# A change to a kernel

A Trainium2 kernel in raw Bass. Each change is traced through the code before it is run; then its result is given, and at the end why.

## The inputs

From the reference program:

~~~python
kernel_name = 'mk_audio_tower_d2_tok_audfeat1024_r4_c1dc9d'
~~~

The reference program's inputs, by name, type and shape:

~~~text
x: float32 [8, 512, 375]
L0_tok_W: float32 [64, 256]
L0_tok_b: float32 [256]
L0_tok_alpha: float32 [1]
L0_attn_W_in: float32 [3072, 256]
L0_attn_b_in: float32 [3072]
L0_attn_W_out: float32 [256, 1024]
L0_attn_b_out: float32 [256]
L0_ffn_gate_w: float32 [16, 256]
L0_ffn_gate_bias: float32 [16]
L0_ffn_w1: float32 [16, 128, 256]
L0_ffn_w2: float32 [16, 256, 128]
L0_ffn_w3: float32 [16, 128, 256]
L0_ffn_ws1: float32 [128, 256]
L0_ffn_ws2: float32 [256, 128]
L0_ffn_ws3: float32 [128, 256]
L1_attn_Wq: float32 [256, 256]
L1_attn_Wk: float32 [256, 256]
L1_attn_Wv: float32 [256, 256]
L1_attn_Wbeta: float32 [256, 16]
L1_attn_b_beta: float32 [16]
L1_attn_Wo: float32 [256, 256]
L1_attn_b_o: float32 [256]
L1_attn_ln_g: float32 [256]
L1_attn_ln_b: float32 [256]
L1_ffn_gate_W: float32 [8, 256]
L1_ffn_w1_e: float32 [8, 256, 1024]
L1_ffn_w3_e: float32 [8, 256, 1024]
L1_ffn_w2_e: float32 [8, 1024, 256]
L1_ffn_w1_s: float32 [8, 256, 128]
L1_ffn_w3_s: float32 [8, 256, 128]
L1_ffn_w2_s: float32 [8, 128, 256]
~~~

## The kernel

This version passes the check below. Parts that the changes do not touch are left out, as marked.

~~~python
import numpy as np
import concourse.bass as bass
from concourse import mybir
from contextlib import ExitStack
F32 = mybir.dt.float32
ALU = mybir.AluOpType
ACT = mybir.ActivationFunctionType
AX = mybir.AxisListType
B, L, N = 8, 512, 375
D, DK = 256, 64
P = 125
TB = N // P
TT = B * TB
LC = L // 128
DC = D // 128
# ... lines 16 to 18 left out
E0, F0 = 16, 128
E1, F1 = 8, 1024
# ... lines 21 to 27 left out
SLOTS0 = (TOPK0 * B * N + E0 * (SR0 - 1)) // SR0
SLOTS = (TOPK1 * B * N + E1 * (SR - 1)) // SR
MOST0, MOST1 = -(-B * N // SR0), -(-B * N // SR)
LAG = 5
RING = 6
TURNS0 = -(-SLOTS0 // RING)
EXPERT_BITS = 4
assert E0 <= 2 ** EXPERT_BITS and EXPERT_BITS * RING <= 24
W0 = 4 * F0 + D
RW = D + 1
FIRST, REST = (0, 1), tuple(range(2, FC1))
NOWHERE = 1 << 24
EPS = 1e-5
SCALE = HD ** -0.5
MASKED = -1e30
BIG = 3e38
PRIMED = dict(tok_free=3, xt_ready=1, turned=1, stage_copied=2, xt_ready5=1, turned5=1, stage_copied5=1,
              pj_read=2, rope_ready=2, masked=2, exped=2, ptT_ready=1, o_normed=1, po_added=2,
              hid0_ready=2, y0_added=2, rowsT0_ready=2, unit0_made=2, unitT0_ready=2, result0_copied=2,
              u_made=2, vs_ready=1, beta_ready=1, scanned=2, scan_out=1, l1_added=1,
              hid1_ready=2, y1_added=2, shid_ready=2, xsT_ready=2, ysb_ready=4)
def wait_apart(eng, sem, value, unused):
    eng.wait_ge(sem, value)
    eng.sem_inc(unused, 1)
class Count:
    def __init__(self, eng, sem):
        self.eng, self.sem, self.n = eng, sem, 0
    def __call__(self, ins):
        ins.then_inc(self.sem, 1)
        self.n += 1
        self.eng.wait_ge(self.sem, self.n)
class Unit:
    def __init__(self, b, hp, par):
        self.b, self.hp, self.par = b, hp, par
        self.u = b * HP + hp
def build(nc, x, dct, tok_w, tok_b, tok_alpha, w_in, b_in, w_out, b_out, sincos, mask, ident_in,
          gate0_w, gate0_b, ffn0_w, l1_w, l1_wk, l1_b_beta, l1_wo, l1_rows, gate1_w, ffn1_w, earlier,
          route_rows0, digits, route_rows, dest_in, empty_row, out):
    ctx = ExitStack()
    with ctx:
        def sb(name, shape):
            return ctx.enter_context(nc.sbuf_tensor(name, shape, F32))
# ... lines 70 to 75 stand in the diff
        ident = sb("ident", [128, 128])
        stage = sb("norm_stage", [P, 2, TB, D])
        stats, mean_var, deviation, inverse = (
            [sb(f"{name}{i}", [P, TB, *dims]) for i in range(2)]
            for name, dims in (("stats", [6]), ("mean_var", [2]), ("std", []), ("inverse_std", [])))
        stats4 = sb("own_stats", [P, TB, 6])
        mean_var4 = sb("own_mean_var", [P, TB, 2])
        deviation4 = sb("own_std", [P, TB])
        inverse4 = sb("own_inverse_std", [P, TB])
        eps = sb("eps", [P, 1])
        alpha = sb("alpha", [P, 1])
        alpha_b = sb("alpha_b", [P, D])
        bout_rows = sb("bout_rows", [P, D])
        l1rows = sb("l1_rows", [P, 3, D])
        one = sb("weight_one", [P, 1])
        gate_k0 = sb("gate_of_choice0", [P, TOPK0, TT])
        pos_k0 = ctx.enter_context(nc.sbuf_tensor("row_of_choice0", [P, TOPK0, TT], mybir.dt.uint32))
        place0 = ctx.enter_context(nc.sbuf_tensor("place0", [SR0, RING], mybir.dt.uint32))
        slot_experts0 = ctx.enter_context(nc.sbuf_tensor("slot_experts0", [1, TURNS0], mybir.dt.int32))
        half_shared = sb("shared_weight", [P, 1])
        gate_k = sb("gate_of_choice", [P, TOPK1, TT])
        pos_k = ctx.enter_context(nc.sbuf_tensor("row_of_choice", [P, TOPK1, TT], mybir.dt.uint32))
        place = ctx.enter_context(nc.sbuf_tensor("place", [128, 2, 2], mybir.dt.uint32))
        slot_expert = ctx.enter_context(nc.sbuf_tensor("slot_expert", [1, SLOTS], mybir.dt.int32))
        dest = ctx.enter_context(nc.sbuf_tensor("dest", [P, TOPK0, TT], mybir.dt.int32))
        xs0_dram = nc.dram_tensor("expert_rows0", [SLOTS0 * SR0, RW], F32, kind="Internal").ap()
        ys0_dram = nc.dram_tensor("expert_results0", [TOPK0 * B * N, D], F32, kind="Internal").ap()
        xs_dram = nc.dram_tensor("expert_rows", [SLOTS * SR, RW], F32, kind="Internal").ap()
        ys_dram = nc.dram_tensor("expert_results", [TOPK1 * B * N, D], F32, kind="Internal").ap()
        g0w = sb("gate0_w", [128, DC, E0])
        g1w = sb("gate1_w", [128, DC, E1])
        g0b = sb("gate0_b", [P, E0])
        small = sb("small", [P, 6, TT * E0])
        AR = 22900
        arena = sb("arena", [128, AR])
        class Arena:
            def __init__(self):
# ... lines 113 to 170 left out
        on = xn_flat[:, HP * UW:HP * UW + 2 * TB * 128].rearrange("p (i t h d) -> p i t h d", i=2, t=TB, h=2)
        a = Arena()
        w0_shared = a.take(128, W0)
        hid = a.take(128, 2, GN)
        sg = a.take(128, 2, GN)
        routed0_at = a.at
        cmpA = a.take(P, TT, E0, E0)
        turn_number = a.take(1, TURNS0)
        digits0 = a.take(P, RING)
        R0 = Router(a, E0, TOPK0, TURNS0 * RING, MOST0, SR0, gate_k0, pos_k0, slot_experts0,
                    (bank[1][0:P, 0:TT * E0], bank[2][0:P, 0:TT * E0]))
        a = Arena()
        a.at = routed0_at
        w0 = a.take(128, E0, W0)
        rows0 = a.take(SR0, RING, RW)
        rowsT0 = a.take(128, 2, DC, SR0)
        silu0 = a.take(SR0, 2, F0)
        unit0 = a.take(SR0, 2, F0)
        unitT0 = a.take(128, 2, SR0)
        result0 = a.take(SR0, RING, D)
        a = Arena()
        l1w = a.take(128, DC, 4, D)
        lraw = a.take(128, DC, 2 * D + H1)
        lwo = a.take(128, DC, D)
        hsum = a.take(128, DC, 2, H1)
        bbeta = a.take(128, DC)
        behind = 2 * 3 * DC * F1
        assert a.at <= behind // 2
        a.at = behind
        back0 = a.take(P, TOPK0, TB, D)
        vsb = a.take(128, 2, N)
        bet = a.take(128, 2, N)
        uu = a.take(128, 2, N)
        ss = a.take(128, 2, N)
        oo = a.take(128, DC, N)
        ztmp = a.take(P, TB, D)
# ... lines 207 to 213 stand in the diff
        fw = a.take(128, 2, 3 * DC * F1)
        fhid = a.take(128, 2, FC1, GN)
        fsg = a.take(128, 2, GN)
        a = Arena()
        a.take(128, 2, 3 * DC * F1)
        shid = a.take(128, 2, FC1, SR)
        ssg = a.take(128, 2, SR)
        xs = a.take(128, 2, 2, RW)
        xsT = a.take(128, 2, DC, SR)
        ysb = a.take(128, 2, 2, D)
        a = Arena()
        back = a.take(P, TOPK1, TT, D)
        oT = sb("heads_T", [128, 2, N])
        S = {}
        def s(name):
            if name not in S:
                S[name] = sem(name)
            return S[name]
        phase_done = s("phase_done")
        block = ctx.enter_context(nc.Block())
        def norm_sem(name, k):
            return s(name) if k < 3 else s(name + "5")
        def in_norm(name, k, n):
            return norm_sem(name, k), (k * B if k < 3 else 0) + n
        def barrier(eng, k):
            eng.drain().then_inc(phase_done, 1)
            eng.wait_ge(phase_done, 5 * k)
        def tile_of(buf, g):
            return buf[:, bass.ds(g, 1), 0:D].rearrange("p o d -> p (o d)")
        def walk_batches(step, eng):
            step(0, None, 0)
            with eng.Fori(0, B // 2 - 1) as bb:
                step(2 * bb + 1, 2 * bb, 1)
                step(2 * bb + 2, 2 * bb + 1, 0)
            step(B - 1, B - 2, 1)
            step(None, B - 1, 0)
        def walk_lagged(step, eng):
            def run(b):
                step(*[b - d if not isinstance(b, int) or 0 <= b - d < B else None for d in range(LAG + 1)])
            for b in range(LAG):
                run(b)
            with eng.Fori(LAG, B) as b:
                run(b)
            for b in range(B, B + LAG):
                run(b)
        def walk_slots0(eng, step):
            def run(m, i):
                near = []
                for d in (2, 1, 0, -1):
                    turn = m + (i + d) // RING
                    n = RING * turn + (i + d) % RING
                    near.append((n, (i + d) % RING, turn) if not isinstance(n, int) or 0 <= n < SLOTS0 else None)
# ... lines 266 to 274 left out
        def walk_units(eng, step):
            def run(b, hp, par):
                near = []
                for d in (2, 1, 0, -1, -2):
                    ub, uh = b, hp + d
                    if isinstance(hp, int):
                        ub, uh = (b - 1, uh + HP) if uh < 0 else (b + 1, uh - HP) if uh >= HP else (b, uh)
                    there = not isinstance(ub, int) or 0 <= ub < B
                    near.append(Unit(ub, uh, (par + d) % 2) if there else None)
# ... lines 284 to 295 left out
            with eng.Fori(1, B - 1) as b:
                batch(b)
            batch(B - 1)
            run(B - 1, HP, 0)
            run(B - 1, HP + 1, 1)
        @block.sync
        def _(sp):
# ... lines 303 to 314 left out
            with sp.Fori(1, B // 2) as bb:
# ... lines 316 to 326 left out
            sp.dma_start(g0w[:, :, :], gate0_w).then_inc(s("load_rows"), 16)
            sp.dma_start(g1w[:, :, :], gate1_w).then_inc(s("load_rows"), 16)
# ... lines 329 to 336 left out
            sp.dma_start(w0_shared, ffn0_w[E0]).then_inc(s("w0_shared"), 16)
            barrier(sp, 3)
            sp.dma_start(w0, ffn0_w[0:E0].rearrange("e p n -> p e n")).then_inc(s("w0_ready"), 16)
# ... lines 340 to 366 left out
            with sp.Fori(1, B) as b:
                wait_apart(sp, s("summed0"), b, s("unused"))
                load_back0(b)
            sp.dma_start(fw[:, 1], ffn1_w[E1]).then_inc(s("w1_shared"), 16)
# ... lines 371 to 374 left out
            def slot_weights(slot, i, first=False):
                e = sp.value_load(slot_expert[0:1, bass.ds(slot, 1)], min_val=0, max_val=E1 - 1)
# ... lines 377 to 398 left out
                    sp.wait_ge(s("place_ready"), slot - 1)
                    slot_rows(slot, i)
                    slot_weights(slot, i)
            sp.wait_ge(s("slot_turned"), SLOTS - 2)
            sp.wait_ge(s("place_ready"), SLOTS - 2)
            slot_rows(SLOTS - 1, 0)
            slot_weights(SLOTS - 1, 0)
            for i in range(2):
                n = (SLOTS + 1 - i) // 2
                for a_ in range(2):
                    sp.wait_ge(s(f"y_sent{i}{a_}"), 16 * n)
            barrier(sp, 8)
            yv = ys_dram.rearrange("(k t p) d -> p k t d", k=TOPK1, p=P)
            for q in range(4):
                for k in range(TOPK1):
                    sp.dma_start(back[:, k, q * 6:(q + 1) * 6, :], yv[:, k, q * 6:(q + 1) * 6, :])\
                        .then_inc(s(f"back{q}"), 16)
            ov = out.rearrange("(t p) d -> p t d", p=P)
            for q in range(4):
                sp.wait_ge(s("summed"), q + 1)
                sp.dma_start(ov[:, q * 6:(q + 1) * 6, :], Hs[:, q * 6:(q + 1) * 6, :]).then_inc(s("stored"), 16)
            sp.wait_ge(s("stored"), 64)
        @block.tensor
        def _(pe):
            def turn_batch(k, b, i):
                pe.wait_ge(*in_norm("stage_ready", k, b + 1))
                pe.wait_ge(*in_norm("xt_ready", k, b + 1))
                for c in range(DC):
                    for t in range(TB):
                        m = pe.transpose(bank[4 + c][:, t * P:(t + 1) * P], stage[:, i, t, c * 128:(c + 1) * 128],
                                         ident[0:P, 0:P])
                m.then_inc(norm_sem("turned", k), 1)
            def turn_normed(k, source=None):
                def step(b, before, i):
                    if b is not None and source:
                        source(b, i)
# ... lines 435 to 446 stand in the diff
                              start=True, stop=True)
            m.then_inc(s("cw_made"), 1)
            pe.wait_ge(s("cw_ready"), 1)
            def transform(b, i):
                pe.wait_ge(s(f"x_ready{i}"), b * 8 + (16 - 8 * i))
                for t in range(TB):
                    pe.wait_ge(s("tok_free"), b * TB + t + 1)
                    for c in range(LC):
                        m = pe.matmul(bank[t][0:P, 0:D], xbuf[:, i, c, t * P:(t + 1) * P], cw[:, c, :],
                                      start=(c == 0), stop=(c == LC - 1))
                    m.then_inc(s("tok_made"), 1)
            turn_normed(0, transform)
            barrier(pe, 1)
            pe.wait_ge(s("load_attn"), 80)
            def project(w, t):
                pe.wait_ge(s("xtb_ready"), w.b * TB + t + 1)
                pe.wait_ge(s("pj_read"), w.u * TB + t + 1)
                for c in range(DC):
                    m = pe.matmul(bank[(w.par + t) % 2][0:P, 0:UW], xtb[:, c, t * P:(t + 1) * P],
                                  win[:, c, bass.ds(w.hp * UW, UW)], start=(c == 0), stop=(c == DC - 1))
                m.then_inc(s("pj_made"), 1)
            def turn_qk(w, before):
                pe.wait_ge(s("rope_ready"), (w.u + 1) * TB + 2)
                if before:
                    pe.wait_ge(s("oT_ready"), before.u + 1)
                for k in range(2):
                    for t in range(TB):
                        m = pe.transpose(bank[2 + k][:, t * P:(t + 1) * P],
                                         rk[:, w.par, t, 2 * k:2 * k + 2, :].rearrange("p a b -> p (a b)"),
                                         ident[0:P, 0:P])
                m.then_inc(s("qk_turned"), 1)
            def scores(w, g):
                h, qt = g // TB, g % TB
                pe.wait_ge(s("qkT_ready"), w.u + 1)
                pe.wait_ge(s("masked"), w.u * 6 + g + 1)
                pe.matmul(bank[4 + g % 2][0:P, 0:(qt + 1) * P], qT[:, w.par, h, qt * P:(qt + 1) * P],
                          kT[:, w.par, 0:(qt + 1) * P], start=True, stop=True).then_inc(s("scored"), 1)
# ... lines 484 to 509 left out
            def project_out(w, ahead, bk, tiles):
# ... lines 511 to 513 left out
                for j, t in enumerate(tiles):
                    m = pe.matmul(bank[bk][0:P, j * D:(j + 1) * D], oT[:, w.par, t * P:(t + 1) * P],
                                  wout[:, bass.ds(w.hp, 1), :].rearrange("p o d -> p (o d)"), start=True, stop=True)
                m.then_inc(s("po_made"), 1)
            def attend(w2, w1, w, l1, l2):
                for g in range(6):
                    if l1:
                        turn_probs(l1, g)
                    if w:
                        scores(w, g)
# ... lines 524 to 528 left out
                        turn_heads(l2)
                    if w1 and g == 3:
                        turn_qk(w1, l2)
                    if l2 and g == 4:
                        project_out(l2, w1, 3, (0, 1))
                    if l2 and g == 5:
                        project_out(l2, w1, 2, (2,))
                if l1:
                    weigh(l1, 5)
            walk_units(pe, attend)
            barrier(pe, 2)
            def feed_forward(k, fc, i, w1_at, w3_at, w2_at, hidden, between=None):
                def group_pair(gg, between=None):
                    for j in range(2):
                        for f in range(fc):
                            n = (2 * gg + j) * fc + f
                            r = f % 2 if fc > 1 else j
                            pe.wait_ge(s(f"hid{k}_ready"), n + 1)
                            for w, bk, name in ((w1_at, 0, "up"), (w3_at, 2, "side")):
                                for c in range(DC):
                                    m = pe.matmul(bank[bk + r][:, 0:GN], w(i, c, f),
                                                  XT[:, c, bass.ds((2 * gg + j) * GN, GN)],
                                                  start=(c == 0), stop=(c == DC - 1))
                                m.then_inc(s(f"{name}{k}_made"), 1)
                        if between and j == 0:
                            between()
                    for j in range(2):
                        group = 2 * gg + j
                        pe.wait_ge(s(f"hid{k}_ready"), (group + 1) * fc + 2)
                        for h in range(GT // 2):
                            pe.wait_ge(s(f"y{k}_added"), 2 * group + h + 1)
                            for t in range(2):
                                for f in range(fc):
                                    m = pe.matmul(bank[4 + h][0:P, t * D:(t + 1) * D],
                                                  hidden(j, f)[:, (2 * h + t) * P:(2 * h + t + 1) * P], w2_at(i, f),
                                                  start=(f == 0), stop=(f == fc - 1))
                            m.then_inc(s(f"y{k}_ready"), 1)
# ... lines 566 to 575 stand in the diff
                for counts, w in zip(R.counts, (R.earlier, R.ones)):
                    m = pe.matmul(counts, w, R.any.rearrange("p t e -> p (t e)"), start=True, stop=True)
                m.then_inc(s("counted"), 1)
            count_chosen(0, R0)
            barrier(pe, 3)
            w0s = w0_shared[:, 0:4 * F0].rearrange("p (w c n) -> p w c n", w=2, c=DC)
            def w0_1(i, c, f):
                return w0s[:, 0, c, :]
            def w0_3(i, c, f):
                return w0s[:, 1, c, :]
            def w0_2(i, f):
                return w0_shared[:, 4 * F0:W0]
            def hid0(j, f):
                return hid[:, j, :]
            pe.wait_ge(s("w0_shared"), 16)
            feed_forward(0, 1, 0, w0_1, w0_3, w0_2, hid0)
            barrier(pe, 4)
            turns_at_hand = {}
            def expert_of(slot, fresh):
                n, i, turn = slot
                if fresh:
                    turns_at_hand[0] = pe.value_load(slot_experts0[0:1, bass.ds(turn, 1)], min_val=0,
                                                     max_val=2 ** (EXPERT_BITS * RING) - 1)
                return (turns_at_hand[0] >> (EXPERT_BITS * i)) & (2 ** EXPERT_BITS - 1)
            def slot0(n2, n1, n0, l1):
                down_expert = up_expert = None
                if l1:
                    down_expert = expert_of(l1, l1[1] == RING - 1 or isinstance(l1[0], int) and l1[0] == SLOTS0 - 1)
                if n1:
                    up_expert = expert_of(n1, n1[1] in (0, 1))
                if n2:
                    n, i, turn = n2
                    pe.wait_ge(s(f"rows0_ready{i}"), 16 * turn + 16)
                    pe.wait_ge(s("rowsT0_ready"), n + 1)
                    for c in range(DC):
                        m = pe.transpose(bank[i % 2][:, c * SR0:(c + 1) * SR0], rows0[:, i, c * 128:(c + 1) * 128],
                                         ident[:, :])
                    m.then_inc(s("rows0_turned"), 1)
                if n1:
                    n, i, turn = n1
                    pe.wait_ge(s("rowsT0_ready"), n + 3)
                    pe.wait_ge(s("unit0_made"), n + 1)
                    for c in range(DC):
                        m = pe.matmul(bank[2 + i % 2][0:SR0, 0:2 * F0].rearrange("p (w n) -> p w n", w=2),
                                      rowsT0[:, i % 2, c, :],
                                      w0[:, bass.ds(up_expert, 1), 0:4 * F0].rearrange("p o (w c n) -> p (o w) c n", w=2, c=DC)
                                      [:, :, c, :], start=(c == 0), stop=(c == DC - 1))
                    m.then_inc(s("up0_slot"), 1)
                if n0:
                    n, i, turn = n0
                    pe.wait_ge(s("unit0_made"), n + 3)
                    pe.wait_ge(s("unitT0_ready"), n + 1)
                    pe.transpose(bank[4 + i % 2][:, 0:SR0], unit0[:, i % 2, :], ident[:, :])\
                        .then_inc(s("unit0_turned"), 1)
                if l1:
                    n, i, turn = l1
                    pe.wait_ge(s("unitT0_ready"), n + 3)
                    pe.wait_ge(s("result0_copied"), n + 1)
                    pe.matmul(bank[6 + i % 2][0:SR0, 0:D], unitT0[:, i % 2, :],
                              w0[:, bass.ds(down_expert, 1), 4 * F0:W0].rearrange("p o n -> p (o n)"), start=True, stop=True)\
                        .then_inc(s("result0_made"), 1)
            pe.wait_ge(s("w0_ready"), 16)
            walk_slots0(pe, slot0)
            barrier(pe, 5)
            def products(b, c, qs):
                for q in qs:
                    pe.wait_ge(s(("u_made", "vs_ready", "beta_ready", "scan_out")[q]), DC * b + c + (2 if q == 0 else 1))
                    for kc in range(DC):
# ... lines 644 to 649 stand in the diff
                        pe.wait_ge(s("l1w_ready"), 1)
                    pe.wait_ge(s("xt_ready"), 2 * B + b2 + 2)
                    products(b2, 0, (0, 1))
                if b3 is not None:
                    pe.wait_ge(s("scan_out"), DC * b3 + DC + 1)
                    pe.wait_ge(s("l1_added"), b3 + 1)
                    for t in range(TB):
                        for c in range(DC):
                            m = pe.matmul(bank[6 + t // 2][0:P, t % 2 * D:(t % 2 + 1) * D], oo[:, c, t * P:(t + 1) * P],
                                          lwo[:, c, :], start=(c == 0), stop=(c == DC - 1))
                    m.then_inc(s("l1_out"), 1)
                if b2 is not None:
                    products(b2, 0, (2, 3))
                if b5 is not None:
                    pe.wait_ge(s("xt_ready"), 2 * B + (B if b1 is None else b1) + 1)
                    turn_batch(3, b5, 1)
                if b2 is not None:
                    products(b2, 1, (0, 1))
                if b1 is not None:
                    if b5 is not None:
                        pe.wait_ge(s("xt_ready5"), b5 + 2)
# ... lines 671 to 680 stand in the diff
            def w1_1(i, c, f):
                return f13[:, i, 0, c, f * 128:(f + 1) * 128]
            def w1_3(i, c, f):
                return f13[:, i, 1, c, f * 128:(f + 1) * 128]
            def w1_2(i, f):
                return f2[:, i, f, :]
            def hid1(j, f):
                return fhid[:, j, f, :]
            pe.wait_ge(s("w1_shared"), 16)
            feed_forward(1, FC1, 1, w1_1, w1_3, w1_2, hid1, lambda: count_chosen(1, R1))
            barrier(pe, 7)
            def turn_rows(slot, i):
                pe.wait_ge(s(f"xs_ready{i}"), slot * 8 + (16 - 8 * i))
                pe.wait_ge(s("xsT_ready"), slot + 1)
                for c in range(DC):
                    for a_ in range(2):
                        m = pe.transpose(bank[2 + i][:, (2 * c + a_) * 128:(2 * c + a_ + 1) * 128],
                                         xs[:, i, a_, c * 128:(c + 1) * 128], ident[:, :])
                m.then_inc(s("slot_turned"), 1)
            def slot_hidden(slot, i, units):
                if units[0] == 0:
                    pe.wait_ge(s(f"w13_ready{i}"), slot * 8 + (16 - 8 * i))
                    pe.wait_ge(s("xsT_ready"), slot + 3)
                for f in units:
                    pe.wait_ge(s("shid_ready"), slot * FC1 + f + 1)
                    for q, w in enumerate((w1_1, w1_3)):
                        for c in range(DC):
                            m = pe.matmul(bank[f % 2][:, q * SR:(q + 1) * SR], w(i, c, f), xsT[:, i, c, :],
                                          start=(c == 0), stop=(c == DC - 1))
                    m.then_inc(s("slot_up"), 1)
            def slot_result(slot, i):
                pe.wait_ge(s(f"w2_ready{i}"), slot * 8 + (16 - 8 * i))
                pe.wait_ge(s("shid_ready"), (slot + 1) * FC1 + 2)
                pe.wait_ge(s("ysb_ready"), 2 * slot + 2)
                for a_ in range(2):
                    for f in range(FC1):
                        m = pe.matmul(bank[4 + 2 * i + a_][:, 0:D], shid[:, i, f, a_ * 128:(a_ + 1) * 128], w1_2(i, f),
# ... lines 718 to 734 left out
        def _(act):
            def deviations(k, b):
                act.wait_ge(*in_norm("var_ready", k, b + 1))
                act.activation(deviation[k // 3][:, :], mean_var[k // 3][:, :, 1], ACT.Sqrt, bias=eps[:, 0:1])\
                    .then_inc(norm_sem("sd_ready", k), 1)
            def copy_batch(k, b):
                act.wait_ge(*in_norm("turned", k, b + 2))
                for c in range(DC):
                    ins = act.activation(XT[:, c, bass.ds(b * N, N)], bank[4 + c][:, 0:N], ACT.Copy)
                ins.then_inc(norm_sem("xt_ready", k), 1)
            def copy_turned(k):
                def step(b, before, i):
                    if b is not None:
                        deviations(k, b)
                    if before is not None:
                        copy_batch(k, before)
                walk_batches(step, act)
            act.wait_ge(s("eps_ready"), 1)
            copy_turned(0)
            barrier(act, 1)
            def exps(w, g):
                h, qt = g // TB, g % TB
                wd, o = (qt + 1) * P, (0, P, 3 * P)[qt]
                act.wait_ge(s("masked"), w.u * 6 + g + 3)
                act.activation(pr[:, w.par, h, o:o + wd], sm[:, g % 2, 0:wd], ACT.Exp, bias=nmax[:, g % 2:g % 2 + 1],
                               scale=-1.0).then_inc(s("exped"), 1)
            def copy_probs(w, g):
                wd = (g % TB + 1) * P
                act.wait_ge(s("p_turned"), w.u * 6 + g + 1)
                act.activation(ptT[:, g % 2, 0:wd], bank[6][0:P, 0:wd], ACT.Copy).then_inc(s("ptT_ready"), 1)
            def attend(w2, w1, w, l1, l2):
                for g in range(6):
                    if l1:
                        copy_probs(l1, g)
                    if g == 0 and l1:
                        exps(l1, 5)
                    if g and w:
                        exps(w, g - 1)
                    if g == 1 and l2:
                        act.wait_ge(s("o_turned"), l2.u + 1)
                        act.activation(oT[:, l2.par, :], bank[2][:, 0:N], ACT.Copy).then_inc(s("oT_ready"), 1)
            walk_units(act, attend)
            barrier(act, 2)
            def silus(k, fc, e, sgv):
                with act.Fori(0, NG // 2) as gg:
                    for j in range(2):
                        for f in range(fc):
                            n = (e * NG + 2 * gg + j) * fc + f
                            r = f % 2 if fc > 1 else j
                            act.wait_ge(s(f"up{k}_made"), n + 1)
                            act.wait_ge(s(f"hid{k}_ready"), n + 1)
# ... lines 786 to 792 stand in the diff
            def slot0(n2, n1, n0, l1):
                if n2:
                    n, i, turn = n2
                    act.wait_ge(s("rows0_turned"), n + 1)
                    act.activation(rowsT0[:, i % 2].rearrange("p c n -> p (c n)"), bank[i % 2][:, 0:D], ACT.Copy)\
                        .then_inc(s("rowsT0_ready"), 1)
                if n1:
                    n, i, turn = n1
                    act.wait_ge(s("up0_slot"), n + 1)
                    act.wait_ge(s("unit0_made"), n + 1)
                    act.activation(silu0[:, i % 2, :], bank[2 + i % 2][0:SR0, 0:F0], ACT.Silu)\
                        .then_inc(s("slot0_silu"), 1)
            walk_slots0(act, slot0)
            barrier(act, 5)
            def decay(b, c):
                act.wait_ge(s("l1_made1"), DC * b + c + 1)
                act.wait_ge(s("u_made"), DC * b + c + 1)
                act.activation(vsb[:, c, :], bank[1][:, 0:N], ACT.Copy).then_inc(s("vs_ready"), 1)
                act.wait_ge(s("l1_made2"), DC * b + c + 1)
                act.wait_ge(s("scanned"), DC * b + c + 1)
                act.activation(bet[:, c, :], bank[2][:, 0:N], ACT.Sigmoid, bias=bbeta[:, c:c + 1])\
                    .then_inc(s("beta_ready"), 1)
            def attend1(b0, b1, b2, b3, b4, b5):
                if b2 is not None:
                    decay(b2, 0)
                if b5 is not None:
                    copy_batch(3, b5)
                if b0 is not None:
                    act.wait_ge(s("back0_ready"), (b0 + 1) * (16 * TOPK0))
                    for k in range(TOPK0):
                        for t in range(TB):
                            ins = act.activation(back0[:, k, t, :], back0[:, k, t, :], ACT.Copy,
                                                 scale=gate_k0[:, k, bass.ds(b0 * TB + t, 1)])
                    ins.then_inc(s("scaled0"), 1)
                if b2 is not None:
                    decay(b2, 1)
                if b1 is not None:
                    copy_batch(2, b1)
                if b3 is not None:
                    act.wait_ge(s("var4_ready"), b3 + 1)
                    act.activation(deviation4[:, :], mean_var4[:, :, 1], ACT.Sqrt, bias=eps[:, 0:1])\
                        .then_inc(s("sd4_ready"), 1)
                if b4 is not None:
                    deviations(3, b4)
                if b0 is not None:
# ... lines 838 to 840 left out
            act.wait_ge(s("gate1_made"), 1)
            act.wait_ge(s("gate1_max"), 1)
            act.activation(small[:, 1, 0:TT * E1], small[:, 0, 0:TT * E1], ACT.Exp).then_inc(s("gate1_exp"), 1)
# ... lines 844 to 873 left out
        def _(pool):
            pool.memset(eps[:, :], EPS).then_inc(s("eps_ready"), 1)
            def keep_batch(k, b, i):
                pool.wait_ge(*in_norm("stage_ready", k, b + 1))
                pool.tensor_copy(XN[:, bass.ds(b * TB, TB), 0:D], stage[:, i]).then_inc(norm_sem("stage_copied", k), 1)
            def keep_normed(k):
                with pool.Fori(0, B // 2) as bb:
# ... lines 881 to 886 left out
            def place_tile(b, t):
                if not isinstance(b, int) or b > 0:
                    pool.wait_ge(s("pj_made"), b * HP * TB - TB + t + 1)
                pool.tensor_copy(xtb[:, :, t * P:(t + 1) * P], XT[:, :, bass.ds(b * N + t * P, P)])\
# ... lines 891 to 901 left out
            def attend(w2, w1, w, l1, l2):
                if w2 and isinstance(w2.hp, int) and w2.hp == 0:
# ... lines 904 to 908 left out
                if w and isinstance(w.hp, int) and w.hp == 0:
# ... lines 910 to 928 left out
            def slot0(n2, n1, n0, l1):
                if l1:
                    n, i, turn = l1
                    if not isinstance(turn, int) or turn > 0:
# ... lines 933 to 936 left out
                    pool.indirect_dma_start(out=ys0_dram,
                                            out_offset=bass.IndirectOffsetOnAxis(ap=place0[:, i:i + 1], axis=0),
                                            in_=result0[:, i, :], in_offset=None, bounds_check=TOPK0 * B * N - 1,
# ... lines 940 to 942 left out
            def attend1(b0, b1, b2, b3, b4, b5):
                if b5 is not None:
                    keep_batch(3, b5, 1)
                if b0 is not None:
                    pool.wait_ge(s("scaled0"), b0 + 1)
                    if not isinstance(b0, int) or b0 > 0:
# ... lines 949 to 953 left out
                if b1 is not None:
                    keep_batch(2, b1, 0)
                if b3 is not None:
                    z = XN[:, bass.ds(b3 * TB, TB), 0:D]
                    wait_apart(pool, s("normed4"), b3 + 1, s("unused"))
                    pool.tensor_tensor(z, z, l1rows[:, 1, :].unsqueeze(1).to_broadcast([P, TB, D]), ALU.mult)\
                        .then_inc(s("scaled4"), 1)
                    wait_apart(pool, s("scaled4"), b3 + 1, s("unused"))
# ... lines 962 to 970 left out
            def send_results(slot, i, first=False):
# ... lines 972 to 978 left out
                for a_ in range(2):
                    pool.wait_ge(s("ysb_ready"), 2 * slot + a_ + 5)
                    pool.sem_inc(s("unused"), 1)
                    pool.indirect_dma_start(out=ys_dram,
                                            out_offset=bass.IndirectOffsetOnAxis(
                                                ap=place[:, i, a_:a_ + 1], axis=0),
                                            in_=ysb[:, i, a_, :], in_offset=None, bounds_check=TOPK1 * B * N - 1,
# ... lines 986 to 994 left out
        def _(v):
# ... lines 996 to 998 left out
            def variances(k, b, src):
# ... lines 1000 to 1002 left out
                wait_apart(v, *in_norm("stats_ready", k, b + 1), s("unused"))
# ... lines 1004 to 1006 left out
            def normalise_batch(k, b, i, src, kept=None):
                v.wait_ge(*in_norm("sd_ready", k, b + 1))
                v.reciprocal(inverse[k // 3][:, :], deviation[k // 3][:, :]).then_inc(norm_sem("inverse_ready", k), 1)
                v.wait_ge(*in_norm("inverse_ready", k, b + 1))
                v.wait_ge(*in_norm("turned", k, b + 1))
                if kept is not None:
# ... lines 1013 to 1017 left out
            def normalise(k, src, kept=None, source=None):
                def step(b, before, i):
                    if before is not None:
                        normalise_batch(k, before, 1 - i, src, kept)
                    if b is not None:
# ... lines 1023 to 1065 left out
            def mask_scores(w, g):
                wd = (g % TB + 1) * P
                v.wait_ge(s("exped"), w.u * 6 + g + 1)
                wait_apart(v, s("scored"), w.u * 6 + g + 1, s("unused"))
# ... lines 1070 to 1080 left out
            def add_out(w, n, bk, t, tiles):
# ... lines 1082 to 1085 left out
                v.tensor_tensor(h, bank[bk][0:P, 0:tiles * D], h, ALU.add).then_inc(s("po_added"), 1)
# ... lines 1087 to 1104 left out
            def top(src, e, out_ap, keep_n, before, T):
# ... lines 1106 to 1116 left out
                if keep_n is not None:
                    chain(v.tensor_scalar(out_ap, out_ap, float(keep_n), None, ALU.is_lt))
            def sm3(k, e):
                return small[:, k, 0:TT * e].rearrange("p (t e) -> p t e", e=e)
            v.wait_ge(s("gate0_sig"), 1)
            sig, sbias = sm3(0, E0), sm3(1, E0)
            chain(v.tensor_tensor(sbias, sig, g0b[:, :].unsqueeze(1).to_broadcast([P, TT, E0]), ALU.add))
            s4 = sbias.rearrange("p t (g e) -> p (t g) e", g=4)
            gm = small[:, 2, 0:TT * 4]
            chain(v.tensor_reduce(gm, s4, AX.X, ALU.max))
            kp = small[:, 3, 0:TT * 4]
# ... lines 1128 to 1130 left out
            off = small[:, 4, 0:TT * 4]
# ... lines 1132 to 1134 left out
            top(sbias, E0, R0.rank, None, cmpA, TT)
# ... lines 1136 to 1255 left out
            def decay_values(b, c, before=None):
# ... lines 1257 to 1265 left out
                if before is not None:
                    v.wait_ge(s("l1_out"), before + 1)
                v.tensor_tensor(oo[:, c, :], bank[3][:, 0:N], ss[:, c, :], ALU.mult).then_inc(s("scan_out"), 1)
            def attend1(b0, b1, b2, b3, b4, b5):
                if b5 is not None:
                    normalise_batch(3, b5, 1, Hs, kept=1)
                if b1 is not None:
                    normalise_batch(2, b1, 0, Hs, kept=B + 2)
                if b2 is not None:
                    decay_values(b2, 0, b3)
                if b3 is not None:
                    z = XN[:, bass.ds(b3 * TB, TB), 0:D]
                    v.wait_ge(s("l1_out"), b3 + 1)
                    v.wait_ge(s("stage_copied"), B + b3 + 3)
                    v.tensor_tensor(ztmp[:, 0:2, :], bank[6][0:P, :].rearrange("p (t d) -> p t d", t=2),
                                    l1rows[:, 0, :].unsqueeze(1).to_broadcast([P, 2, D]), ALU.add)
                    v.tensor_tensor(ztmp[:, 2, :], bank[7][0:P, 0:D], l1rows[:, 0, :], ALU.add)\
                        .then_inc(s("l1_added"), 1)
                    v.wait_ge(s("l1_added"), b3 + 2)
                    v.tensor_tensor(z, z, ztmp[:, :, :], ALU.add).then_inc(s("z_made"), 1)
                    wait_apart(v, s("z_made"), b3 + 1, s("unused"))
                    for t in range(TB):
                        ins = v.bn_stats(stats4[:, t, :], tile(XN, b3 * TB + t))
                    ins.then_inc(s("stats4_ready"), 1)
                    wait_apart(v, s("stats4_ready"), b3 + 1, s("unused"))
                    for t in range(TB):
                        ins = v.bn_aggr(mean_var4[:, t, :], stats4[:, t, :])
                    ins.then_inc(s("var4_ready"), 1)
                if b2 is not None:
                    decay_values(b2, 1)
                if b4 is not None:
                    h = Hs[:, bass.ds(b4 * TB, TB), :]
                    v.wait_ge(s("offset4"), b4 + 1)
                    v.tensor_tensor(h, h, XN[:, bass.ds(b4 * TB, TB), 0:D], ALU.add).then_inc(s("h_added"), 1)
                    wait_apart(v, s("h_added"), b4 + 1, s("unused"))
                    variances(3, b4, Hs)
                if b0 is not None:
                    combine(b0)
                    variances(2, b0, Hs)
                    if isinstance(b0, int) and b0 == 0:
                        prepare_weights()
                if b3 is not None:
                    v.wait_ge(s("sd4_ready"), b3 + 1)
                    v.reciprocal(inverse4[:, :], deviation4[:, :]).then_inc(s("inverse4_ready"), 1)
                    v.wait_ge(s("inverse4_ready"), b3 + 1)
                    for t in range(TB):
                        g = b3 * TB + t
                        ins = v.tensor_scalar(tile(XN, g), tile(XN, g), mean_var4[:, t, 0:1], inverse4[:, t:t + 1],
                                              ALU.subtract, ALU.mult)
                    ins.then_inc(s("normed4"), 1)
# ... lines 1316 to 1322 stand in the diff
                v.wait_ge(s("gate1_made"), 1)
                chain(v.tensor_reduce(reduced, scores, AX.X, ALU.max))
                v.tensor_tensor(below, scores, reduced.unsqueeze(2).to_broadcast([P, TT, E1]), ALU.subtract)\
                    .then_inc(s("gate1_max"), 1)
            def softmax():
                v.wait_ge(s("gate1_exp"), 1)
                chain(v.tensor_reduce(reduced, probs, AX.X, ALU.add))
                chain(v.reciprocal(reduced, reduced))
                chain(v.tensor_tensor(probs, probs, reduced.unsqueeze(2).to_broadcast([P, TT, E1]), ALU.mult))
            def rank_experts():
                top(probs, E1, R1.rank, None, compare1, TT)
            choose, find_rows, find_experts = route(1, R1, probs)
            def find_all():
                find_rows()
                find_experts()
                chain(v.tensor_scalar(gate_k[:, :, :], gate_k[:, :, :], 0.5, None, ALU.mult))
                v.sem_inc(s("routed"), 1)
            def hid1(j, f):
                return fhid[:, j, f, :]
            experts(1, FC1, fsg, hid1, lambda g: half_shared[:, 0:1],
                    {(0, 0): below_maximum, (0, 1): softmax, (0, 3): rank_experts, (0, 5): choose, (1, 1): find_all})
            barrier(v, 7)
            def slot_units(slot, i):
                for f in range(FC1):
                    v.wait_ge(s("slot_silu"), slot * FC1 + f + 1)
                    v.tensor_tensor(shid[:, i, f, :], bank[f % 2][:, SR:2 * SR], ssg[:, f % 2, :], ALU.mult)\
                        .then_inc(s("shid_ready"), 1)
            with v.Fori(0, (SLOTS - 1) // 2) as ss_:
                slot_units(2 * ss_, 0)
                slot_units(2 * ss_ + 1, 1)
            slot_units(SLOTS - 1, 0)
            barrier(v, 8)
            for q in range(4):
                v.wait_ge(s(f"back{q}"), 32)
                for k in range(TOPK1):
                    for t in range(6 * q, 6 * q + 6):
                        ins = v.scalar_tensor_tensor(Hs[:, t, :], back[:, k, t, :], gate_k[:, k, t:t + 1], Hs[:, t, :],
# ... lines 1360 to 1362 left out
def kernel(x, L0_tok_W, L0_tok_b, L0_tok_alpha, L0_attn_W_in, L0_attn_b_in, L0_attn_W_out, L0_attn_b_out,
# ... lines 1364 to 1384 left out
    earlier = (np.arange(P)[:, None] < np.arange(P)[None, :]).astype(np.float32)
    route_rows0, route_rows1 = (
        np.concatenate([np.tile(np.arange(TT) > 0, e), np.arange(most) * rows, np.arange(slots), np.ones(e),
                        np.arange(choices)]).astype(np.float32)
        for e, most, rows, slots, choices in ((E0, MOST0, SR0, TURNS0 * RING, TOPK0), (E1, MOST1, SR, SLOTS, TOPK1)))
    digits = (2.0 ** (EXPERT_BITS * np.arange(RING))).astype(np.float32)
    dest = np.arange(TOPK0 * B * N, dtype=np.int32).reshape(TOPK0, TT, P).transpose(2, 0, 1)
# ... lines 1392 to 1419 left out
    out = nc.dram_tensor("result_dram", [B * N, D], F32, kind="ExternalOutput").ap()
    build(nc, *args, out)
    r = run_bass_kernel_spmd(nc, [arrays], core_ids=[0])
    return r.results[0]["result_dram"].reshape(B, N, D)
~~~

## The check

Each version is built for the chip and then run in the instruction-level simulator with its race detector on. The run must end, and the outputs must be finite and agree with the reference within bounds. A version can fail by a data race, a semaphore race, a deadlock, NaN or inf, wrong values, a read of memory that it has not written, or a refusal by the build. The simulator fills memory that was never written with NaN and refuses most reads of bytes that still belong to an earlier tile. The race detector takes semaphore waits and drains, with what follows from them, as order. Queue order serves between TensorE's matmuls and transposes, except in the row-tile case below; on another engine it does not order a compute instruction's write after an earlier compute instruction's read, whatever the distance. It also counts as data races, when nothing orders them, two engines on one PSUM bank and 32-partition quadrant, reads included; two matmuls from different row tiles of one tiling mode into one bank and quadrant; and two Pool instructions in which different Q7 cores both read or both write the same 16 partitions, the cores being counted from each operand's start partition. A wait on an engine's compute instruction covers its earlier compute instructions. Most reads of SBUF or PSUM bytes last written under another tensor's name are refused, padding included.

## Change 1, to the kernel above

~~~diff
--- before.py
+++ after.py
@@ -70,6 +70,8 @@
         def sem(name):
             return ctx.enter_context(nc.semaphore(name))
         bank = [ctx.enter_context(nc.psum_tensor(f"bank{i}", [128, 512], F32)) for i in range(8)]
+        scores0 = bank[0][0:P, 0:TT * E0]
+        scores1 = bank[7][0:P, D:D + TT * E1]
         Hs = sb("hidden", [P, TT, D])
         XN = sb("normed", [P, TT, RW])
         XT = sb("normed_T", [128, DC, B * N])
@@ -207,7 +209,7 @@
         sum0 = a.take(P, TB, D)
         a = Arena()
         R1 = Router(a, E1, TOPK1, SLOTS, MOST1, SR, gate_k, pos_k, slot_expert,
-                    (bank[7][0:P, 0:TT * E1], bank[7][0:P, TT * E1:2 * TT * E1]))
+                    (bank[6][0:P, 0:TT * E1], bank[6][0:P, TT * E1:2 * TT * E1]))
         compare1 = a.take(P, TT, E1, E1)
         assert a.at <= 3 * DC * F1
         a = Arena()
@@ -435,12 +437,13 @@
                     if before is not None:
                         turn_batch(k, before, 1 - i)
                 walk_batches(step, pe)
-            def gate_scores(w, e, bk, sem_name):
-                for t in range(TT):
+            def gate_scores(k, b, w, scores, e):
+                pe.wait_ge(*in_norm("xt_ready", k, b + 2))
+                for t in range(b * TB, (b + 1) * TB):
                     for c in range(DC):
-                        m = pe.matmul(bank[bk][0:P, t * e:(t + 1) * e], XT[:, c, t * P:(t + 1) * P], w[:, c, :],
+                        m = pe.matmul(scores[:, t * e:(t + 1) * e], XT[:, c, t * P:(t + 1) * P], w[:, c, :],
                                       start=(c == 0), stop=(c == DC - 1))
-                m.then_inc(s(sem_name), 1)
+                return m
             pe.wait_ge(s("load_tok"), 80)
             for c in range(LC):
                 m = pe.matmul(bank[c // 2][:, (c % 2) * D:(c % 2 + 1) * D], cT[:, c * 128:(c + 1) * 128], tokw,
@@ -566,10 +569,12 @@
                 group_pair(0, between)
                 with pe.Fori(1, NG // 2) as gg:
                     group_pair(gg)
-            turn_normed(1)
-            pe.wait_ge(s("xt_ready"), 2 * B + 1)
             pe.wait_ge(s("load_rows"), 96)
-            gate_scores(g0w, E0, 0, "gate0_made")
+            for b in range(B):
+                turn_batch(1, b, b % 2)
+                if b:
+                    gate_scores(1, b - 1, g0w, scores0, E0)
+            gate_scores(1, B - 1, g0w, scores0, E0).then_inc(s("gate0_made"), 1)
             def count_chosen(k, R):
                 pe.wait_ge(s(f"load_route{k}"), 48 if k == 0 else 32)
                 pe.wait_ge(s("chosen"), k + 1)
@@ -644,6 +649,7 @@
                         m = pe.matmul(bank[q][:, 0:N], l1w[:, kc, q, c * 128:(c + 1) * 128],
                                       XT[:, kc, bass.ds(b * N, N)], start=(kc == 0), stop=(kc == DC - 1))
                     m.then_inc(s(f"l1_made{q}"), 1)
+            scored = []
             def attend1(b0, b1, b2, b3, b4, b5):
                 if b2 is not None:
                     if isinstance(b2, int) and b2 == 0:
@@ -671,10 +677,15 @@
                     turn_batch(2, b1, 0)
                 if b2 is not None:
                     products(b2, 1, (2, 3))
+                if isinstance(b5, int):
+                    for b in range(len(scored), min(len(scored) + 2, b5)):
+                        gate_scores(3, b, g1w, scores1, E1)
+                        scored.append(b)
             walk_lagged(attend1, pe)
-            pe.wait_ge(s("xt_ready5"), B + 1)
+            for b in range(len(scored), B):
+                m = gate_scores(3, b, g1w, scores1, E1)
+            m.then_inc(s("gate1_made"), 1)
             barrier(pe, 6)
-            gate_scores(g1w, E1, 6, "gate1_made")
             fwv = fw.rearrange("p i (w n) -> p i w n", w=3)
             f13 = fwv[:, :, 0:2, :].rearrange("p i w (c n) -> p i w c n", c=DC)
             f2 = fwv[:, :, 2, :].rearrange("p i (f n) -> p i f n", f=FC1)
@@ -786,7 +797,7 @@
                             act.activation(sgv[:, r, :], bank[r][:, 0:GN], ACT.Silu).then_inc(s(f"silu{k}"), 1)
             copy_turned(1)
             act.wait_ge(s("gate0_made"), 1)
-            act.activation(small[:, 0, :], bank[0][0:P, 0:TT * E0], ACT.Sigmoid).then_inc(s("gate0_sig"), 1)
+            act.activation(small[:, 0, :], scores0, ACT.Sigmoid).then_inc(s("gate0_sig"), 1)
             barrier(act, 3)
             silus(0, 1, 0, sg)
             barrier(act, 4)
@@ -1316,7 +1327,7 @@
             walk_lagged(attend1, v)
             barrier(v, 6)
             v.memset(half_shared[:, :], 0.5 / E1)
-            scores = bank[6][0:P, 0:TT * E1].rearrange("p (t e) -> p t e", e=E1)
+            scores = scores1.rearrange("p (t e) -> p t e", e=E1)
             reduced = small[:, 2, 0:TT]
             below, probs = sm3(0, E1), sm3(1, E1)
             def below_maximum():
~~~

### Trace

1. Hunks in order.
 - Build head: names scores0 = bank 0, columns 0:384 (TT·E0 = 24·16), and scores1 = bank 7, columns 256:448 (TT·E1 = 24·8), on 125 partitions.
 - Router R1: its two count areas move from bank 7 to bank 6, columns 0:192 and 192:384.
 - gate_scores: now per batch, with a wait on xt_ready or xt_ready5 at b + 2; returns the last matmul.
 - Phase 1 on TensorE: `turn_normed(1)` becomes an unrolled loop that interleaves gate0 scores; the wait at 2B + 1 goes.
 - `scored = []`, and gate1 scores at the end of attend1 when b5 is an int; the rest follow walk_lagged; gate1_made is raised before barrier 6.
 - ScalarE reads scores0; VectorE reads scores1 after barrier 6.

2. Does the per-batch wait cover the XT reads of gate0? xt_ready is primed at 1, and norm 0 adds 8. `in_norm("xt_ready", 1, b + 2)` is 8 + b + 2. For b = 0 that is 10 = 1 + 8 + 1, so batch 0 has been copied; b = 3 asks for 13; b = 7 asks for 17, equal to the removed 2·8 + 1. ScalarE's `copy_batch(k, before)` writes the XT columns and raises the count on its last activation. Closed.

3. turn_batch(1, b) waits for xt_ready 8 + b + 1, meaning batch b − 1 copied, and that copy waits for turned of b − 1, already issued. The score wait for b − 1 is the same number. After b = 7 the last score waits for the copy of batch 7, which needs turned of 7. Slot parity b % 2 matches walk_batches: 0 gives 0, 1 gives 1, 7 gives 1. No cycle.

4. Bank 0 in phase 1: the transposes write banks 4 and 5, and the scores write bank 0. Earlier users of bank 0 (attention projections) end before barrier 2. ScalarE reads scores0 after gate0_made, raised on the very last matmul, and feed_forward writes bank 0 only after barrier 3. Count areas for R0 are banks 1 and 2. Columns up to 384 of 512 fit. This part is ordered.

5. Accumulation bits: each score group is c = 0 with start, then c = 1, back to back on TensorE. The Trainium skill's PSUM page says a start clears bits over the whole bank and quadrants but leaves data. In bank 7 the l1 output group (t = 2, columns 0:256) is likewise complete before any score group of its trip starts. No group is open when another starts, so finished sums in columns 256:448 survive.

6. R1 in bank 6: during feed_forward(1) banks 0 to 5 are used, so counts in bank 6 touch neither those nor scores in bank 7. The l1 outputs in bank 6 were read by VectorE before barrier 6. Fine.

7. When do the gate1 scores run inside attend1? walk_lagged calls run(b) for b = 0..4 with b5 None, Fori 5..7 with a register b5 (not an int), then b = 8..12 with b5 = 3..7. At b = 8: b5 = 3, b3 = 5, b2 = 6, b1 = 7, b0 None. `range(0, min(0 + 2, 3))` gives batches 0 and 1. Their waits are xt_ready5 ≥ 2 and ≥ 3; TensorE has already passed xt_ready5 ≥ b5 + 2 = 5. XT data are therefore ready.

8. Bank 7 in the same trip. TensorE writes `bank[6 + t // 2]` with t = 2, bank 7 columns 0:256, for b3 = 5 and raises l1_out. VectorE then runs `v.tensor_tensor(ztmp[:, 2, :], bank[7][0:P, 0:D], l1rows[:, 0, :], ALU.add)` and raises l1_added. Is that read ordered before the scores written to bank 7, columns 256 onward? The columns differ, but the bank and the quadrants are the same.

9. List the TensorE waits after l1_out at b = 8.
 - products(6, 0, (2, 3)): beta_ready and scan_out ≥ 13. Primed at 1, 12 increments: chunks up to (5, 1).
 - turn_batch(3, 3): stage_ready5 and xt_ready5, with the xt_ready wait before it.
 - products(6, 1, (0, 1)): u_made ≥ 15, primed at 2, so 13 increments, through (6, 0); vs_ready ≥ 14, through (6, 0).
 - xt_ready5 ≥ 5: ScalarE's copy_batch(3, 3).
 - turn_batch(2, 7): stage_ready and xt_ready of earlier work; VectorE's normalise_batch(2, 7) stands before its b3 block.
 - products(6, 1, (2, 3)): beta_ready ≥ 14, through (6, 0); scan_out ≥ 14, through (6, 0).

10. In VectorE's program, decay_values(6, 0, 5) comes first, then the b3 block with the bank 7 read, then decay_values(6, 1). The highest scan_out that TensorE needs, 14, is met by decay_values(6, 0), before the bank 7 read. The ScalarE steps waited on are decay(6, 0) and copy_batch(3, 3), both ahead of `var4_ready`, ScalarE's only printed wait in this trip that follows VectorE's b3 block. The l1_added wait, b3 + 1 = 6 with one primed, covers the read of batch 4 only. Nothing orders VectorE's read for batch 5 before the score matmuls.

11. The other direction does not order them either: VectorE waits only for l1_out ≥ 6, raised before the scores are issued. The same pattern repeats at b = 9 (b3 = 6, batches 2 and 3) and at b = 10 (b3 = 7, batch 4). At b = 9, b2 = 7, and the waits again stop at (7, 0). At b = 10 b2 and b1 are None, leaving turn_batch(3, 5), whose stage comes from before the b3 block.

12. Remaining places: the tail runs batches left over, the last needing xt_ready5 ≥ 9 = 1 + 8, reachable. gate1_made before barrier 6 is consumed after it. Left-out lines 1257 to 1265 belong to decay_values, and the count of scan_out in it is printed, so they do not add the missing order.

13. Weighing: phase 1 and the accumulation bits hold up. The unordered pair in bank 7, a VectorE read of columns 0:256 against TensorE writes to columns 256 and up in the same quadrants, exists on every schedule, since no wait covers it. The check counts that as a data race, and it should be reported at trip b = 8.

Verdict before the run: it fails with a data race (chance of passing: 5 in 100).

### Result

The version failed with a data race.

~~~text
PsumBankConflict: PSUM bank conflict (core 0): PE WRITE(bank7) and the earlier DVE READ(bank7) both use PSUM bank 7, partitions 0-31, and nothing orders them: the earlier instruction is DVE instruction #3035 and engine PE is only synchronized with DVE instructions through #3033.
Prior Instruction I-11405 : DVE TensorTensor out=[dt.float32@arena_set+19622:[[22900, 125], [1, 256]]] in=[dt.float32@bank7_set:[[512, 125], [1, 256]], dt.float32@l1_rows_set:[[768, 125], [1, 256]]] op=AluOpType.add  update:S[l1_added]++1
Current Instruction I-4589 :  PE Matmult wait:S[xt_ready5]>=2 out=[dt.float32@bank7_set+256:[[512, 125], [1, 8]]] in=[dt.float32@gate1_w_set:[[16, 128], [1, 8]], dt.float32@normed_T_set:[[6000, 128], [1, 125]]] start_tensor_calc=True stop_tensor_calc=False tile_size=(128, 128) tile_position=(0, 0) 
~~~

## Trying a fix

Steps 8 to 11 found it: DVE #3035, the bank7 read that raises l1_added, races PE's `gate_scores(3, b, ...)` matmul waiting xt_ready5>=2; PE is ordered only through #3033. A repair needs `l1_added` at b3 + 2 before each trip's scores, covering b3 = 5, 6 and 7.

~~~diff
--- before.py
+++ after.py
@@ -679,4 +679,6 @@
                     products(b2, 1, (2, 3))
                 if isinstance(b5, int):
+                    if b3 is not None:
+                        pe.wait_ge(s("l1_added"), b3 + 2)
                     for b in range(len(scored), min(len(scored) + 2, b5)):
                         gate_scores(3, b, g1w, scores1, E1)
~~~

With one primed, `l1_added` reaches b3 + 2 only when VectorE has finished the bank 7 read of batch b3. Trips 11 and 12 have no b3, and trip 10 already covers batch 7. The risk is a deadlock, but the VectorE block needs only `l1_out` and products that TensorE issued earlier in the trip, and its next increment follows its own wait for the count. A second fault in the bank 6 counts, hidden so far, remains possible but looks unlikely. Chance of passing: 90 in 100.

The patched version passed the check.

The run confirms that `pe.wait_ge(s("l1_added"), b3 + 2)` orders VectorE's bank 7 read before the scores; the patched version was not run on a chip. It cures the fault and gives up the overlap of trips 8 to 10's scores with that read. The forecast's "needs only `l1_out` and products" is false: VectorE's b3 block also waits for Pool's `stage_copied`, which an earlier trip's `keep_batch(2, b1, 0)` supplies.

## Why change 1 failed

Disjoint columns do not help: the check, and the PSUM page of the Trainium skill, ask for order between two engines on one bank and quadrant. Before the change the gate scores stood after `barrier(pe, 6)`, behind all of VectorE's reads of the l1 outputs. A chip is exposed too: if the accesses overlap, the skill gives `PSUM_COLLISION` and mostly wrong data for the reader. Whether they overlap here was not run.

The trace in hindsight. The verdict before the run was right. Steps 8 to 10 decided it: one bank, disjoint columns, and waits that stop before VectorE's bank 7 read.

Step 10 is false where it calls `var4_ready` "ScalarE's only printed wait in this trip that follows VectorE's b3 block". `deviations(3, b4)` also waits there, on `var_ready5` >= 5, which VectorE's later b4 block supplies. It comes after `var4_ready` on ScalarE, so the finding stands. Step 11's "VectorE waits only for l1_out" also leaves out the printed `stage_copied` wait, which a Pool copy of an earlier trip meets, so it gives no order against the scores.

Step 6's "banks 0 to 5" rests on GT, which is left out, though the count `2 * group + h + 1` suggests two values of h. The patched version settles the doubts about phase 1, the R1 areas and deadlock for the simulator.

To carry over. When matmuls move from behind a barrier into a pipelined loop, list every other engine's reads and writes of the target bank in the quadrants written, at any column, and recount with the primed values whether a wait on either side orders the current trip's access against the matmuls and not just the previous trip's.
